# A change to a kernel

A Trainium2 kernel in raw Bass for eight cores. Each change is traced through the code before it is run; then its result is given, and at the end why.

## The inputs

The reference program's inputs, by name, type and shape, before any split over the cores:

~~~text
L0_attn_x: float32 [4, 2048, 2048]
L0_attn_w_qkv: float32 [2048, 6144]
L0_attn_w_g: float32 [2048, 2048]
L0_attn_w_proj: float32 [2048, 2048]
L0_attn_gn_weight: float32 [2048]
L0_attn_gn_bias: float32 [2048]
L0_ffn_simple_bias: float32 [2048]
L0_ffn_w_down: float32 [32, 2048]
L0_ffn_w_up: float32 [2048, 32]
L0_ffn_w_router: float32 [3, 2048]
L0_ffn_ln1_scale: float32 [2048]
L0_ffn_ln1_bias: float32 [2048]
L0_ffn_wq: float32 [2048, 2048]
L0_ffn_wk: float32 [2048, 2048]
L0_ffn_wv: float32 [2048, 2048]
L0_ffn_wo: float32 [2048, 2048]
L0_ffn_ln2_scale: float32 [2048]
L0_ffn_ln2_bias: float32 [2048]
L0_ffn_w_ff1: float32 [8192, 2048]
L0_ffn_w_ff2: float32 [2048, 8192]
~~~

## The kernel

This version passes the check below. Parts that the changes do not touch are left out, as marked.

~~~python
import numpy as np
import ml_dtypes
from contextlib import ExitStack
import concourse.bass as bass
import concourse.mybir as mybir
from concourse import bacc
from concourse.bass_utils import run_bass_kernel_spmd
F32 = mybir.dt.float32
BF16 = mybir.dt.bfloat16
I32 = mybir.dt.int32
U32 = mybir.dt.uint32
AF = mybir.ActivationFunctionType
ALU = mybir.AluOpType
AX = mybir.AxisListType
P = 128
BFDT = ml_dtypes.bfloat16
C = 2048
# ... lines 18 to 24 stand in the diff
U_F1, U_F2, U_WD, U_N = 160, 224, 288, 289
F_VEC, F_IOTA, F_EYE, F_ONE, F_KCOL, F_B, F_EPS, F_EPS1, F_TINY, F_N = \
    0, 96, 608, 736, 864, 880, 881, 882, 883, 884
GNW, GNB, LN1S, LN1B, LN2S, LN2B = range(6)
# ... lines 29 to 32 left out
class Role:
    def __init__(self, left, own, parts):
        self.L, self.OT = left, own
        self.TT = left + own
        self.OWN, self.TK = own * P, self.TT * P
        self.own_ch, self.all_ch = chunks(self.OWN), chunks(self.TK)
        self.ranges = []
        t0 = 0
        for n in parts:
            self.ranges.append((t0, n, t0 * P, n * P))
            t0 += n
        self.NR = len(parts)
        self.range_of = [r for r, (t, n, _, _) in enumerate(self.ranges) for _ in range(n)]
# ... lines 46 to 52 left out
    def plan_s0(self):
        L, TT = self.L, self.TT
        it = []
        def v(p, t):
            it.append(("V", p, t))
            if 1 <= t <= L:
                it.append(("S", p, t - 1))
        nv = 0
        for t in range(TT):
            it.append(("T", t))
# ... lines 63 to 65 left out
            else:
                if 1 <= t <= L:
                    it.append(("K", 0, t - 1))
# ... lines 69 to 74 left out
        for p in range(1, 4):
            for t in range(L):
                it.append(("K", p, t))
# ... lines 78 to 83 left out
    def plan_pieces(self):
# ... lines 85 to 91 left out
        nt = len(own_ch)
# ... lines 93 to 114 left out
        step = 1 if self.L else 2
        for st in range(self.OT):
# ... lines 117 to 127 left out
    def plan_ffn(self):
# ... lines 129 to 161 left out
        for h in range(H):
            big = [x for x in ph[h + 1] if x[0] in ("FK", "FV")]
            T = 4 * len(big)
# ... lines 165 to 171 left out
    def plan_units(self):
        L, TT = self.L, self.TT
        un, self.umap = [], {}
# ... lines 175 to 197 left out
        for ct in range(CT):
# ... lines 199 to 228 left out
        for ct in range(CT):
            add(("WO", ct), U_WO + ct, s[k % 8], ("wo", (ct, self.NR - 1)))
            k += 1
        for q in range(4):
            for i in range(16):
                add(("F1", q * 16 + i), U_F1 + q * 16 + i, s[k % 8], ("f1", (q * 16 + i, self.NR - 1)))
                k += 1
            for ct in range(CT):
                add(("F2", q, ct), U_F2 + q * 16 + ct, s[k % 8], ("f2", (q, ct, self.NR - 1)))
                k += 1
        self.units = un
        def after(m):
            u = max(self.umap[x[:2]] for x in self.pieces[:m + 1] if x[0] in ("K", "Q", "G"))
            return u + 8
        ex = {}
        ex.setdefault(after(self.pidx[("R1",)]), []).append(("wup",))
        for st in range(self.OT):
# ... lines 246 to 248 left out
            ex.setdefault(after(m), []).append(("slot", st))
        self.extra = ex
        f1 = [(f, r) for r in range(self.NR) for f in range(4)]
        f1 += [(f, r) for f in range(4, 16) for r in range(self.NR)]
        self.ff = [("F1", f, r) for f, r in f1]
        for q in range(4):
            if q:
                self.ff += [("F1", f, r) for f in range(q * 16, q * 16 + 16) for r in range(self.NR)]
# ... lines 257 to 262 stand in the diff
        self.full, self.known = False, {}
        self.now = {}
    def up(self, sem, key, n=1):
        self.now[sem] = self.now.get(sem, 0) + n
        self.known[sem, key] = self.now[sem]
        return n
    def at(self, sem, key):
        return self.known[sem, key] if self.full else 1
# ... lines 271 to 277 left out
class Mem:
    def __init__(self, nc, tag):
        self.nc, self.tag, self.top = nc, tag, 16512
        self.peak = 0
    def new(self, name, shape, dtype):
        n = 1
        for s in shape[1:]:
            n *= s
        b = n * (2 if dtype == BF16 else 4)
        b = (b + 31) // 32 * 32
        t = self.nc.alloc_sbuf_tensor_at(self.tag + name, list(shape), dtype, offset=self.top)
        self.top += b
        self.peak = max(self.peak, self.top)
        assert self.top <= 229344, (name, self.top)
        return t
class Bufs:
    def __init__(self, nc, r, tag, ps):
        m = Mem(nc, tag)
        L, OT, TT, OWN, TK = r.L, r.OT, r.TT, r.OWN, r.TK
        self.ps = ps
        self.cf = m.new("cf", [P, F_N], F32)
# ... lines 299 to 309 left out
        self.m2 = m.new("m2", [P, 2, 16], BF16)
# ... lines 311 to 313 left out
        self.sb6 = m.new("sb6", [P, 4, 8], F32)
        self.idf = m.new("idf", [P, OT], F32)
        self.val = m.new("val", [P, OT], F32)
# ... lines 317 to 325 stand in the diff
        rtop = m.top
# ... lines 327 to 333 stand in the diff
        z1 = m.top
        self.v = m.new("v", [P, OT, C], BF16)
        z2 = m.top
        self.yn = m.new("yn", [P, CT, OWN], BF16)
        z3 = m.top
        m.top = z2
        self.xb = [m.new(f"xb{i}", [P, C], F32) for i in range(3)]
        m.top = z3
# ... lines 342 to 350 left out
        self.xt = [m.new(f"xt{i}", [P, C], BF16) for i in range(2)]
        end = m.top
        m.top = xt
        self.w0 = m.new("w0", [P, C], F32)
        m.top = end
        self.wr = m.new("wr", [P, 2, C], F32)
        m.top = z3b
        self.kb = [m.new(f"kb{i}", [P, OWN], BF16) for i in range(2)]
        self.qb = [m.new(f"qb{i}", [P, OWN], BF16) for i in range(2)]
# ... lines 360 to 363 left out
        self.st = [m.new(f"st{i}", [P, P], BF16) for i in range(2)]
# ... lines 365 to 367 left out
        self.tab = [m.new(f"tab{1 - i}", [P, 4, OWN], BF16) for i in range(2)][::-1]
        m.top = z3
        self.posb = m.new("posb", [P, OWN], F32)
        z3d = m.top
        self.lrm = m.new("lrm", [P, OWN], BF16)
        self.wup = m.new("wup", [P, C], BF16)
        self.rsb = m.new("rsb", [P, OWN], F32)
        gap = m.top
        self.mkr = m.new("mkr", [P, OWN], BF16)
        assert m.top <= zs
        m.top = zs
# ... lines 379 to 384 left out
        self.m1 = m.new("m1", [P, P], BF16)
        self.xg = [m.new(f"xg{i}", [P, C], BF16) for i in range(2)]
        m.top = z1
        self.stg = m.new("stg", [P, C], F32)
        m.top = z1
        self.xs = m.new("xs", [P, CT, OWN], BF16)
        m.top = zs
        self.z = [m.new(f"z{i}", [P, 512], BF16) for i in range(2)]
        self.g = [m.new(f"g{i}", [P, 512], BF16) for i in range(2)]
        m.top = gap
        self.sx = m.new("sx", [P, 512], BF16)
        self.so = [m.new(f"so{i}", [P, 512], BF16) for i in range(1)]
        assert m.top <= zs
        m.top = z3e
        self.so += [m.new(f"so{i}", [P, 512], BF16) for i in range(1, 3)]
        self.xp = [m.new(f"xp{i}", [P, 512], F32) for i in range(3)]
        self.xnp = [m.new(f"xnp{i}", [P, 512], BF16) for i in range(3)]
        self.yo = [m.new(f"yo{i}", [P, 512], F32) for i in range(3)]
        m.top = z2
        self.q = m.new("q", [P, H, OWN], BF16)
        m.top = z1
# ... lines 406 to 408 left out
        self.fk = [m.new(f"fk{i}", [P, TK], BF16) for i in range(2)]
        self.c = [m.new(f"c{i}", [P, OWN], F32) for i in range(2)]
        assert m.top <= z2
# ... lines 412 to 416 left out
        if L:
            assert m.top <= z2
# ... lines 419 to 422 left out
        m.top = x0
        self.x2 = m.new("x2", [P, CT, OWN], F32)
        assert m.top <= z2
        m.top = z2
        self.x2n = m.new("x2n", [P, CT, OWN], BF16)
        m.top = z3
        self.h = m.new("h", [P, 16, OWN], BF16)
        m.top = z3 + 4 * OWN * 2
        self.xr = [m.new(f"xr{i}", [P, OWN], BF16) for i in range(3)]
        self.xc = [m.new(f"xc{i}", [P, W], BF16) for i in range(3)]
        self.xq = [m.new(f"xq{i}", [P, W], BF16) for i in range(3)]
        self.ms = m.new("ms", [P, OWN], F32)
        self.rv = m.new("rv", [P, OWN], F32)
# ... lines 436 to 445 stand in the diff
        self.r, self.b, self.d, self.s, self.c = r, b, d, s, c
    def slot(self, key):
        return self.r.units[self.r.umap[key]][1]
    def wsem(self, key):
        return "w%d" % self.slot(key)
    def fvec(self, k, ct):
        return self.b.cf[:, F_VEC + k * CT + ct:F_VEC + k * CT + ct + 1]
    def fcol(self, k):
        return self.b.cf[:, k:k + 1]
    def bf(self, bank):
        return self.b.ps[bank][:].bitcast(BF16)
    def freed(self, m):
        kind = self.r.pieces[m][0]
        if kind in ("K", "Q"):
            return "pfd", m
        if kind in ("G", "MK", "RR", "PB", "PR"):
# ... lines 462 to 465 left out
    def pe_s0(self, pe):
        r, b, s, c = self.r, self.b, self.s, self.c
        eye = b.cb[:, B_EYE:B_EYE + P]
        pe.wait_ge(s["cst"], c.at("cst", 1))
        pe.wait_ge(s["pz"], c.at("pz", 7))
        for x in r.s0:
            kind, t = x[0], x[-1]
            if kind == "T":
# ... lines 474 to 476 left out
                for k in range(8):
                    i = pe.transpose(self.bf(6)[:, k * P:(k + 1) * P],
                                     b.xt[t % 2][:, k * P:(k + 1) * P], eye)
# ... lines 480 to 482 left out
                for k in range(8):
                    i = pe.transpose(self.bf(7)[:, k * P:(k + 1) * P],
                                     b.xt[t % 2][:, (k + 8) * P:(k + 9) * P], eye)
# ... lines 486 to 556 left out
    def dve_group(self, dve, n):
        r, b, s, c = self.r, self.b, self.s, self.c
        kind, p, t = r.groups[n]
        ps = b.ps[n % 4]
        dve.wait_ge(s["g"], c.at("g", n))
        if kind == "K":
# ... lines 563 to 570 left out
            dve.tensor_tensor(b.tl[0][:], ps[:], cos, op=ALU.mult).then_inc(s["dve"], c.up("dve", ("dk", (n, 0))))
            dve.tensor_tensor(b.tl[1][:].rearrange(half, two=2, e=64),
                              ps[:].rearrange(half, two=2, e=64)[:, :, ::-1, :],
                              sin.rearrange(half, two=2, e=64),
                              op=ALU.mult).then_inc(s["dve"], c.up("dve", ("dk", (n, 1))))
# ... lines 576 to 581 left out
        dve.tensor_reduce(red, ps3, axis=AX.X, op=ALU.add).then_inc(s["dve"], c.up("dve", ("dk", (n, 0))))
# ... lines 583 to 591 left out
        dve.scalar_tensor_tensor(dst.rearrange("p (h e) -> p h e", e=P),
                                 red.unsqueeze(2).broadcast_to([P, 4, P]), -1.0 / P, ps3,
                                 op0=ALU.mult, op1=ALU.add).then_inc(s["ge"], c.up("ge", n))
# ... lines 595 to 603 left out
    def dve_s0(self, dve):
# ... lines 605 to 609 left out
        nt = seq.index(("T", r.TT - 1)) + 1
# ... lines 611 to 620 left out
        for x in seq[:nt]:
            if x[0] == "T":
                t = x[1]
                dve.wait_ge(s["rs"], c.at("rs", t))
                dve.tensor_scalar(b.nm[:, t:t + 1], b.mv[:, t, 0:1], b.rs[:, t:t + 1], -1.0,
                                  op0=ALU.mult, op1=ALU.mult).then_inc(s["nm"], c.up("nm", t))
# ... lines 627 to 629 left out
                dve.tensor_copy(b.xn[:, 8:16, t * P:(t + 1) * P],
                                self.bf(7).rearrange("p (a n) -> p a n", n=P)
                                ).then_inc(s["td"], c.up("td", t))
            elif x[0] != "S":
# ... lines 634 to 636 left out
        dve.tensor_tensor(b.lv[:], b.rs[:], b.rs[:], op=ALU.mult).then_inc(s["rp0"], c.up("rp0", 2))
        first, k = n, 0
        while n < len(r.groups):
# ... lines 640 to 649 left out
        while k < 2 * r.OT:
# ... lines 651 to 653 left out
        m0, m1, m2 = b.mk[:, 0, :], b.mk[:, 1, :], b.mk[:, 2, :]
        ta, tb, tc = b.mt[:, 0, :], b.mt[:, 1, :], b.mt[:, 2, :]
        dve.wait_ge(s["rt"], c.at("rt", 2 * r.OT - 1))
        dve.tensor_scalar(ta, d1, 0.0, None, op0=ALU.is_ge).then_inc(s["dve"], c.up("dve", ("dm", 0)))
        dve.tensor_scalar(tb, d2, 0.0, None, op0=ALU.is_ge).then_inc(s["dve"], c.up("dve", ("dm", 1)))
        dve.tensor_tensor(tc, d2, d1, op=ALU.is_ge).then_inc(s["dve"], c.up("dve", ("dm", 2)))
        dve.wait_ge(s["dve"], c.at("dve", ("dm", 2)))
        dve.tensor_tensor(m0, ta, tb, op=ALU.mult).then_inc(s["dve"], c.up("dve", ("dm", 3)))
        dve.wait_ge(s["dve"], c.at("dve", ("dm", 3)))
        dve.tensor_tensor(ta, m0, tc, op=ALU.mult).then_inc(s["dve"], c.up("dve", ("dm", 4)))
# ... lines 664 to 672 stand in the diff
        for (t0, nt, _, _) in r.ranges:
            dve.memset(b.mt[:, 0, t0:t0 + 1], 0.0).then_inc(s["dve"], c.up("dve", ("dm", k)))
            k += 1
            for o in range(t0 + 1, t0 + nt):
                dve.wait_ge(s["dve"], c.at("dve", ("dm", k - 1)))
                dve.tensor_tensor(b.mt[:, 0, o:o + 1], b.mt[:, 0, o - 1:o], m2[:, o - 1:o],
                                  op=ALU.add).then_inc(s["dve"], c.up("dve", ("dm", k)))
                k += 1
        dve.wait_ge(s["dve"], c.at("dve", ("dm", k - 1)))
        for i, (t0, nt, _, _) in enumerate(r.ranges):
            e = t0 + nt - 1
            dve.tensor_tensor(b.ml[:, i:i + 1], b.mt[:, 0, e:e + 1], m2[:, e:e + 1],
                              op=ALU.add).then_inc(s["dve"], c.up("dve", ("dm", k)))
            k += 1
        dve.tensor_copy(b.m2[:, 1, 0:r.OT], b.mt[:, 0, :]).then_inc(s["dve"], c.up("dve", ("dm", "end")))
# ... lines 688 to 700 left out
    def sp_s0(self, sp):
        r, b, d, s, c = self.r, self.b, self.d, self.s, self.c
        xa = d["x_all"].rearrange("(t p) c -> t p c", p=P)
        rows = d["xn_rows"].rearrange("(t p) c -> t p c", p=P)
        for t in range(3):
            if t == 1:
                sp.dma_start(out=b.cf[:], in_=d["cf"]).then_inc(s["cst"], c.up("cst", 0, 16))
# ... lines 708 to 721 left out
        if r.L:
            while nk < 3:
# ... lines 724 to 743 left out
        sp.dma_start(out=b.w0[:], in_=d["wr"][0:1, :].partition_broadcast(P)
                     ).then_inc(s["wr"], c.up("wr", 2, 16))
# ... lines 746 to 757 left out
    def pe_s1(self, pe):
        r, b, s, c = self.r, self.b, self.s, self.c
        eye = b.cb[:, B_EYE:B_EYE + P]
# ... lines 761 to 766 left out
        for m, x in enumerate(r.pieces):
# ... lines 768 to 781 left out
            elif kind == "R1":
                pe.wait_ge(s["dve"], c.at("dve", ("dm", "end")))
# ... lines 784 to 788 left out
            elif kind == "R2":
                t0, nt, _, _ = r.ranges[x[1]]
                pe.wait_ge(s["dve"], c.at("dve", ("d6", 3)))
                for j in range(nt):
                    pe.wait_ge(s["oh"], c.at("oh", t0 + j))
# ... lines 794 to 798 left out
            elif kind in ("PB", "PR", "RR"):
                if kind == "RR":
                    t0, nt = r.all_ch[x[1]][0] // P, r.all_ch[x[1]][1] // P
                else:
                    t0, nt, _, _ = r.ranges[x[1]]
# ... lines 804 to 836 left out
    def pe_scores(self, pe, a, eye):
        r, b, s, c = self.r, self.b, self.s, self.c
        h, cc = divmod(a, r.NCH)
        ps, col = b.ps[3 + a % 2], cc * 256
        kb, qb = b.kb[h % 2], b.qb[h % 2]
        pe.wait_ge(s["rot"], c.at("rot", r.pidx[("Q", h, col // 512)]))
# ... lines 843 to 854 left out
    def pe_values(self, pe, a):
        r, b, s, c = self.r, self.b, self.s, self.c
        h, cc = divmod(a, r.NCH)
        y, col = b.ps[5 + a % 2], cc * 256
# ... lines 859 to 946 left out
    def dve_s1(self, dve):
# ... lines 948 to 950 left out
        for m, x in enumerate(r.pieces):
# ... lines 952 to 955 left out
            if m in r.at_sc:
# ... lines 957 to 962 left out
                dve.tensor_tensor(b.sc[a % 2][:], b.ps[3 + a % 2][:, 0:384], mask,
                                  op=ALU.mult).then_inc(s["mk"], c.up("mk", a))
# ... lines 965 to 973 left out
            if m in r.at_e2:
# ... lines 975 to 977 left out
                dve.tensor_tensor(b.yn[:, h, cc * 256:cc * 256 + 256], b.ps[5 + a % 2][:, 0:256],
                                  b.ln[a % 2][:], op=ALU.mult).then_inc(s["yn"], c.up("yn", a))
# ... lines 980 to 992 left out
            elif kind == "R1":
                dve.wait_ge(s["pc"], c.at("pc", m))
                dve.wait_ge(s["dve"], c.at("dve", ("dm", "end")))
                dve.tensor_scalar(b.nreg[:, 0:r.NR], ps[:, 32:32 + r.NR], 1.0, None,
                                  op0=ALU.max).then_inc(s["dve"], c.up("dve", ("nr", 0)))
                dve.scalar_tensor_tensor(b.slc[:], ps[:, 0:r.OT], 1.0e4, b.mk[:, 2, :], op0=ALU.add,
                                         op1=ALU.mult).then_inc(s["pfx"], c.up("pfx", m))
# ... lines 1000 to 1027 left out
    def dve_ahead(self, dve, m):
        r, b, s, c = self.r, self.b, self.s, self.c
        kind, i = r.pieces[m][0], r.pieces[m][-1]
        if kind in ("PB", "PR", "RR"):
            if kind == "RR":
                t0, nt, col = r.all_ch[i][0] // P, r.all_ch[i][1] // P, b.rp
                dve.wait_ge(s["act"], c.at("act", ("rp", 1)))
            else:
                t0, nt = r.ranges[i][0:2]
                col = b.idf if kind == "PB" else b.rsl
# ... lines 1038 to 1041 left out
            for k in range(nt):
                dve.tensor_scalar(b.dg[k][:], b.cf[:, F_EYE:F_EYE + P], col[:, t0 + k:t0 + k + 1],
                                  None, op0=ALU.mult).then_inc(s["dg"], c.up("dg", (m, k)))
        elif kind == "R2":
            t0, nt, _, w = r.ranges[i]
# ... lines 1047 to 1049 left out
            for j in range(nt):
                dve.tensor_scalar(b.oh[j][:, 0:w], b.cf[:, F_IOTA:F_IOTA + w],
                                  b.slc[:, t0 + j:t0 + j + 1], None,
                                  op0=ALU.is_equal).then_inc(s["oh"], c.up("oh", t0 + j))
        elif kind == "MK":
# ... lines 1055 to 1057 left out
            for k in range(cw // P):
# ... lines 1059 to 1061 left out
                dve.tensor_scalar(b.m1[:], b.cb[:, B_A1:B_A1 + P], b.mk[:, 1, o:o + 1], None,
                                  op0=ALU.mult).then_inc(s["dve"], c.up("dve", ("dw", (m, k))))
                dve.wait_ge(s["dve"], c.at("dve", ("dw", (m, k))))
                dve.scalar_tensor_tensor(b.mw[k][:], b.cb[:, B_A0:B_A0 + P], b.mk[:, 0, o:o + 1],
                                         b.m1[:], op0=ALU.mult, op1=ALU.add
                                         ).then_inc(s["mw"], c.up("mw", (m, k)))
    def dve_rotate(self, dve, m, x):
        r, b, s, c = self.r, self.b, self.s, self.c
        kind, h, ch = x
        ps = b.ps[m % 3]
        c0, cw = r.own_ch[ch]
# ... lines 1073 to 1080 left out
        dve.tensor_tensor(t1[:, 0:cw], ps[:, 0:cw], tab[:, k, c0:c0 + cw],
                          op=ALU.mult).then_inc(s["dve"], c.up("dve", ("dr", (m, 0))))
        dve.tensor_tensor(t2[0:64, 0:cw], ps[64:128, 0:cw], tab[64:128, k + 1, c0:c0 + cw],
                          op=ALU.mult).then_inc(s["dve"], c.up("dve", ("dr", (m, 1))))
        dve.tensor_tensor(t2[64:128, 0:cw], ps[0:64, 0:cw], tab[0:64, k + 1, c0:c0 + cw],
                          op=ALU.mult).then_inc(s["pfd"], c.up("pfd", m))
# ... lines 1087 to 1089 left out
    def dve_slots(self, dve, m, k):
        r, b, s, c = self.r, self.b, self.s, self.c
        t0, nt, _, w = r.ranges[k]
        ps = b.ps[m % 3]
# ... lines 1094 to 1096 left out
        dve.tensor_copy(b.sb6[:, 0:nt, 0:6], ps[:, 0:nt * 8].rearrange("p (a n) -> p a n", n=8)[:, :, 0:6]
                        ).then_inc(s["pfx"], c.up("pfx", m))
        dve.wait_ge(s["pfx"], c.at("pfx", m))
        def col(i):
            return b.sb6[:, 0:nt, i:i + 1]
        def to(t):
# ... lines 1103 to 1126 stand in the diff
        lc = len(r.own_ch) - 1
        for h in range(H):
            t = "tab%d" % (h % 2)
            if h < 2:
# ... lines 1131 to 1135 left out
            sp.dma_start(out=b.tab[h % 2][:], in_=d["tabf"][h][:, 0:4 * r.OWN].rearrange(
                "p (k n) -> p k n", k=4)).then_inc(s[t], c.up(t, h, 16))
        sp.wait_ge(s["dve"], c.at("dve", ("slc", 0)))
        for k, row in enumerate((32, 64)):
            sp.dma_start(out=b.stg[row:row + 1, :], in_=d["sbias"]).then_inc(s["sbr"], c.up("sbr", k, 16))
        self.sp_slots(sp)
    def sp_slots(self, sp):
# ... lines 1143 to 1146 left out
        for k in range(4):
            sp.dma_start(out=d["xs"][:, k * 4 * r.OWN:(k + 1) * 4 * r.OWN].rearrange(
                "p (a n) -> p a n", n=r.OWN), in_=b.xs[:, k * 4:k * 4 + 4, :]
# ... lines 1150 to 1177 left out
    def act_s3(self, act):
        r, b, s, c = self.r, self.b, self.s, self.c
        N = 4 * r.OT
        todo = self.norm_steps()
        k = 0
        for n in range(N):
# ... lines 1184 to 1187 left out
            while k < len(todo) * (n + 1) // N:
# ... lines 1189 to 1191 left out
            if n >= 3:
                act.wait_ge(s["so%d" % (n % 3)], c.at("so%d" % (n % 3), n - 3))
                act.wait_ge(s["sgd"], c.at("sgd", n - 3))
            act.activation(b.so[n % 3][:], b.ps[n % 3][:], AF.Copy).then_inc(s["scp"], c.up("scp", n))
    def dve_s3(self, dve):
        r, b, s, c = self.r, self.b, self.s, self.c
        N = 4 * r.OT
        todo = self.norm_steps()
        k = 0
        for n in range(N):
            x = n % 3
            dve.wait_ge(s["u"], c.at("u", n))
# ... lines 1204 to 1211 stand in the diff
            dve.wait_ge(s["scp"], c.at("scp", n))
            dve.wait_ge(s["gl"], c.at("gl", n))
            if n:
                dve.wait_ge(s["yd"], c.at("yd", n - 1))
            dve.tensor_tensor(b.sx[:], b.so[x][:], b.g[n % 2][:], op=ALU.mult
# ... lines 1217 to 1220 left out
            dve.tensor_tensor(b.yo[x][:], b.xp[x][:], b.sx[:], op=ALU.add
                              ).then_inc(s["yd"], c.up("yd", n))
    def norm_steps(self):
        r = self.r
        st = []
        for c0, cw in r.all_ch:
            st += [("t", ct, c0, cw) for ct in range(CT)]
        return [("s", ct, 0, r.OWN) for ct in range(CT)] + st
    def dve_norm(self, dve, k, x):
        r, b, s, c = self.r, self.b, self.s, self.c
        kind, ct, c0, cw = x
# ... lines 1232 to 1238 left out
        dve.scalar_tensor_tensor(t, t, self.fvec(LN1S, ct), sc, op0=ALU.mult, op1=ALU.mult
# ... lines 1240 to 1242 left out
        kind, ct, c0, cw = x
# ... lines 1244 to 1246 left out
    def sp_s3(self, sp):
        r, b, d, s, c = self.r, self.b, self.d, self.s, self.c
        N = 4 * r.OT
        def load(n):
            p, t = divmod(n, r.OT)
# ... lines 1252 to 1255 left out
            sp.dma_start(out=b.xnp[x][:], in_=d["xn_rows"][t * P:(t + 1) * P, p * 512:(p + 1) * 512]
                         ).then_inc(s["xl%d" % x], c.up("xl%d" % x, ("n", n), 16))
            sp.dma_start(out=b.xp[x][:], in_=d["x_all"][(r.L + t) * P:(r.L + t + 1) * P,
                                                       p * 512:(p + 1) * 512]
                         ).then_inc(s["xl%d" % x], c.up("xl%d" % x, n, 16))
        for n in range(min(3, N)):
            load(n)
        for n in range(N):
            p, t = divmod(n, r.OT)
            x = n % 3
            sp.wait_ge(s["scp"], c.at("scp", n))
            sp.dma_start(out=d["s_rows"][t * P:(t + 1) * P, p * 512:(p + 1) * 512], in_=b.so[x][:]
                         ).then_inc(s["so%d" % x], c.up("so%d" % x, n, 16))
# ... lines 1269 to 1275 left out
    def pe_regs(self, pe):
# ... lines 1277 to 1279 left out
        for k in range(r.NR):
            val = pe.value_load(b.nreg[0:1, k:k + 1], min_val=1, max_val=r.ranges[k][3])
# ... lines 1282 to 1301 left out
    def act_q(self, act):
        r, b, s, c = self.r, self.b, self.s, self.c
        for n in range(H * r.NR):
# ... lines 1305 to 1307 left out
            act.activation(b.q[:, h, c0:c0 + cw], b.ps[5 + n % 3][:, 0:cw], AF.Copy,
                           scale=float(P) ** -0.5).then_inc(s["qe"], c.up("qe", n))
# ... lines 1310 to 1363 left out
    def rows_landed(self, e):
        s, c = self.s, self.c
        N = 4 * self.r.OT
        for x in range(3):
            n = max(q for q in range(N) if q % 3 == x)
            e.wait_ge(s["so%d" % x], c.at("so%d" % x, n))
            e.wait_ge(s["out%d" % x], c.at("out%d" % x, n))
# ... lines 1371 to 1379 left out
    def pe_tile(self, pe, ti, ones):
# ... lines 1381 to 1399 left out
        _, _, c0, cw = r.ranges[k]
# ... lines 1401 to 1410 left out
        end = j == r.key_tiles[k] - 1
# ... lines 1412 to 1414 left out
        pe.matmul(self.width(b.ps[6 + g % 2][:, 0:cw], k), ones, p, start=(j == 0),
                  stop=end).then_inc(s["fa"], c.up("fa", ti))
# ... lines 1417 to 1432 left out
    def act_s4(self, act):
# ... lines 1434 to 1437 left out
        for what, x in self.ffn_steps():
# ... lines 1439 to 1443 left out
            if what == "begin":
                if x[0] == "QN":
# ... lines 1446 to 1449 left out
                    if e >= 2:
                        act.wait_ge(s["fp"], c.at("fp", r.fidx[("QN",) + divmod(e - 2, r.NR)]))
# ... lines 1452 to 1456 left out
            if x[0] == "FK":
# ... lines 1458 to 1461 left out
                if e >= 2:
                    act.wait_ge(s["fp"], c.at("fp", r.fidx[("KN",) + divmod(e - 2, nk)]))
# ... lines 1464 to 1498 left out
        cw = r.ranges[k][3]
# ... lines 1500 to 1543 left out
    def dve_tile(self, dve, ti):
# ... lines 1545 to 1557 left out
        if 0 <= tm < H * r.TL and self.masked(tm % r.TL):
# ... lines 1559 to 1563 left out
            dve.scalar_tensor_tensor(p, b.posb[:, c0:c0 + cw],
                                     b.cf[:, F_KCOL + o:F_KCOL + o + 1], p, op0=ALU.is_ge,
                                     op1=ALU.mult).then_inc(s["msk"], c.up("msk", tm))
# ... lines 1567 to 1573 left out
        _, _, c0, cw = r.ranges[k]
        g = h * r.NR + k
        dve.wait_ge(s["rd"], c.at("rd", g))
        dve.tensor_tensor(b.q[:, h, c0:c0 + cw], b.ps[4 + g % 2][:, 0:cw], b.rd[g % 2][:, 0:cw],
                          op=ALU.mult).then_inc(s["cx"], c.up("cx", g))
    def pe_s5(self, pe):
        r, b, s, c = self.r, self.b, self.s, self.c
        mean = b.cb[:, B_MEANC:B_MEANC + P]
        NR = r.NR
        pe.wait_ge(s["cx"], c.at("cx", H * NR - 1))
        steps = [(ct, k) for ct in range(CT) for k in range(NR)]
        for n, (ct, k) in enumerate(steps):
# ... lines 1586 to 1601 left out
        ct, k = divmod(n, r.NR)
        cw = r.ranges[k][3]
# ... lines 1604 to 1610 left out
    def act_s5(self, act):
        r, b, s, c = self.r, self.b, self.s, self.c
        NR = r.NR
        for n in range(CT * NR):
            ct, k = divmod(n, NR)
            _, _, c0, cw = r.ranges[k]
            x2 = b.x2[:, ct, c0:c0 + cw]
# ... lines 1618 to 1620 left out
            act.activation(b.xc[n % 3][:, 0:cw], x2, AF.Copy).then_inc(s["xc"], c.up("xc", n))
            act.activation(b.xq[n % 3][:, 0:cw], x2, AF.Square).then_inc(s["xq"], c.up("xq", n))
        for k in range(NR):
# ... lines 1624 to 1629 left out
            for ct in range(CT):
                n = k * CT + ct
                act.wait_ge(s["tb"], c.at("tb", n))
# ... lines 1633 to 1635 left out
    def dve_s5(self, dve):
        r, b, s, c = self.r, self.b, self.s, self.c
        NR = r.NR
# ... lines 1639 to 1649 left out
        for k in range(NR):
# ... lines 1651 to 1655 left out
            dve.tensor_tensor(rv, ms, ms, op=ALU.mult).then_inc(s["dve"], c.up("dve", ("vm", (k, 1))))
            dve.wait_ge(s["dve"], c.at("dve", ("vm", (k, 1))))
            dve.tensor_tensor(rv, b.ps[5 + k][:, 0:cw], rv, op=ALU.subtract).then_inc(s["vr"], c.up("vr", k))
        for k in range(NR):
# ... lines 1660 to 1662 left out
            for ct in range(CT):
                n = k * CT + ct
                ta, tb = b.ta[n % 2][:, 0:cw], b.tb[n % 2][:, 0:cw]
                dve.tensor_tensor(ta, b.x2[:, ct, c0:c0 + cw], ms, op=ALU.subtract
# ... lines 1667 to 1670 left out
                dve.tensor_tensor(tb, ta, rv, op=ALU.mult).then_inc(s["tb"], c.up("tb", n))
    def sp_s5(self, sp):
        r, b, d, s, c = self.r, self.b, self.d, self.s, self.c
        for ct in range(CT):
# ... lines 1675 to 1679 left out
            sp.dma_start(out=b.xr[ct % 3][:], in_=d["xs"][:, ct * r.OWN:(ct + 1) * r.OWN]
                         ).then_inc(s[x], c.up(x, ct, 16))
    def pe_s6(self, pe):
        r, b, s, c = self.r, self.b, self.s, self.c
        eye = b.cb[:, B_EYE:B_EYE + P]
        pe.wait_ge(s["vr"], c.at("vr", r.NR - 1))
        for n, x in enumerate(r.ff):
# ... lines 1687 to 1704 left out
                    rhs = b.h[:, kt, c0:c0 + cw]
                i = pe.matmul(self.width(ps[:, 0:cw], k), wt[:, kt * P:(kt + 1) * P],
                              self.width(rhs, k), start=(kt == 0), stop=(kt == CT - 1))
            if x[0] == "F1":
# ... lines 1709 to 1728 stand in the diff
    def act_s6(self, act):
        r, b, s, c = self.r, self.b, self.s, self.c
        for n, x in enumerate(r.ff):
            k = x[-1]
            _, _, c0, cw = r.ranges[k]
            if x[0] == "F1":
                act.wait_ge(s["f1"], c.at("f1", (x[1], k)))
# ... lines 1736 to 1746 stand in the diff
        for n, x in enumerate(r.ff):
            if x[0] == "F1":
                continue
            k = x[-1]
            _, _, c0, cw = r.ranges[k]
            x2 = b.x2[:, x[2], c0:c0 + cw]
            dve.wait_ge(s["f2"], c.at("f2", x[1:]))
# ... lines 1754 to 1783 stand in the diff
            w = "w%d" % slot
# ... lines 1785 to 1797 stand in the diff
            pool.wait_ge(s["dve"], c.at("dve", ("slc", 0)))
            pool.memset(b.wup[:], 0.0).then_inc(s["wz"], c.up("wz", 0))
            pool.wait_ge(s["wz"], c.at("wz", 0))
            pool.dma_start(out=b.wup[0:32, :], in_=d["wupT"]).then_inc(s["wup"], c.up("wup", 0, 16))
            return
        st = x[1]
# ... lines 1804 to 1809 left out
        if st >= 2:
            pool.wait_ge(s["pc"], c.at("pc", r.pidx[("TS", st - 2, 1)]))
        pool.indirect_dma_start(
# ... lines 1813 to 1846 stand in the diff
        self.pe_s3(pe)
        self.pe_q(pe)
        self.pe_s4(pe)
# ... lines 1850 to 1866 left out
    def sp(self, sp):
        r, s, c = self.r, self.s, self.c
        self.sp_s0(sp)
        self.sp_s1(sp)
        self.sp_s3(sp)
        self.sp_s5(sp)
# ... lines 1873 to 1880 stand in the diff
    nc = bacc.Bacc("TRN2", target_bir_lowering=False)
    with ExitStack() as es:
        def inp(n, shape, dt=F32):
            return nc.dram_tensor(n, shape, dt, kind="ExternalInput").ap()
        def tmp(n, shape, dt=BF16):
            return nc.dram_tensor(n, shape, dt, kind="Internal").ap()
        d = {
            "x_all": inp("x_all", [2048, C]), "wu": inp("wu", [U_N, P, C]),
            "cf": inp("cf", [P, F_N]), "cb": inp("cb", [P, B_N], BF16),
            "tabf": inp("tabf", [H, P, 4 * 1280], BF16),
            "tabk": inp("tabk", [4, 10, P, 2, 512], BF16),
            "wr": inp("wr", [3, C]), "wupT": inp("wupT", [32, C]), "sbias": inp("sbias", [1, C]),
# ... lines 1893 to 1899 stand in the diff
        bodies = [Body(r, Bufs(nc, r, t, ps), d, s, cn)
                  for r, t, cn in zip(ROLES, ("a_", "b_"), counts)]
        block = es.enter_context(nc.Block())
# ... lines 1903 to 1946 left out
def unit_cols(w):
    n = w.shape[1] // P
    return w.reshape(CT, P, n, P).transpose(2, 1, 0, 3).reshape(n, P, C)
def unit_rows(w):
    return w.reshape(4, 4, P, 4, 512).transpose(3, 0, 2, 1, 4).reshape(16, P, C)
# ... lines 1952 to 1976 left out
def tables(role):
# ... lines 1978 to 1990 left out
    co, si = cs(own)
# ... lines 1992 to 1998 left out
    if role.L:
        left = np.arange(role.L * P, dtype=np.float64)
        co, si = cs(left)
# ... lines 2002 to 2005 left out
def const_f(inp):
    cf = np.zeros((P, F_N), np.float32)
# ... lines 2008 to 2015 left out
    cf[[32, 64], F_B] = 1.0
# ... lines 2017 to 2023 left out
    up = (np.arange(P)[:, None] <= np.arange(P)[None, :])
# ... lines 2025 to 2048 left out
    for core in range(8):
# ... lines 2050 to 2060 left out
    for core in range(8):
# ... lines 2062 to 2064 left out
~~~

## The check

Each version is built for the chip and then run in the instruction-level simulator with its race detector on. The run must end, and the outputs must be finite and agree with the reference within bounds. A version can fail by a data race, a semaphore race, a deadlock, NaN or inf, wrong values, a read of memory that it has not written, or a refusal by the build. The simulator fills memory that was never written with NaN and refuses most reads of bytes that still belong to an earlier tile.

## Change 1, to the kernel above

~~~diff
--- before.py
+++ after.py
@@ -18,7 +18,7 @@
 CT = 16
 H = 16
 EPS = 1e-5
-SKIP = 1.0e6
+BACK = [(0, 8), (8, 12), (12, 16)]
 LOG_EXP = "natural_log_exp_and_others"
 U_RV, U_RKT, U_PJ, U_FV = 0, 16, 32, 48
 U_RK, U_RQ, U_G, U_FQ, U_FK, U_WO = 64, 80, 96, 112, 128, 144
@@ -257,6 +257,11 @@
             for ct in range(CT):
                 self.ff += [("F2", q, ct, r) for r in range(self.NR)]
         self.ffidx = {x: n for n, x in enumerate(self.ff)}
+        step = (self.OT + 3) // 4
+        self.back_at = {}
+        for st in range(self.OT):
+            self.back_at.setdefault(8 + st // step, []).append((0, st))
+            self.back_at.setdefault(12 + st // step, []).append((1, st))
 ROLES = [Role(0, 10, [4, 3, 3]), Role(10, 6, [3, 3])]
 class Count:
     def __init__(self):
@@ -317,9 +322,8 @@
         self.rsl = m.new("rsl", [P, OT], F32)
         self.id4 = m.new("id4", [P, OT], F32)
         self.gx = m.new("gx", [P, OT], U32)
-        self.xi = m.new("xi", [P, 4, OT], U32)
-        self.si = m.new("si", [P, 4, OT], U32)
-        self.oi = m.new("oi", [P, 4, OT], U32)
+        self.oi = m.new("oi", [P, 3, OT], U32)
+        self.kp = m.new("kp", [P, OT], F32)
         self.kmx = m.new("kmx", [P, 2, 4], F32)
         self.kma = m.new("kma", [P, 2], F32)
         self.ring = [m.new(f"ring{i}", [P, C], BF16) for i in range(8)]
@@ -327,7 +331,8 @@
         self.R = m.new("R", [P, TK], F32)
         end = m.top
         m.top = rtop
-        self.yt = [m.new(f"yt{i}", [P, 512], F32) for i in range(2)]
+        self.sgb = [m.new(f"sgb{i}", [P, OWN], BF16) for i in range(2)]
+        assert m.top <= end
         m.top = end
         x0 = m.top
         self.xn = m.new("xn", [P, CT, TK], BF16)
@@ -436,10 +441,13 @@
         self.ta = [m.new(f"ta{i}", [P, W], F32) for i in range(2)]
         self.tb = [m.new(f"tb{i}", [P, W], BF16) for i in range(2)]
         m.top = z2
-        self.sgb = m.new("sgb", [P, 4, OWN], BF16)
-        self.xo = [m.new(f"xo{i}", [P, 512], F32) for i in range(OT)]
-        self.sv = [m.new(f"sv{i}", [P, 512], BF16) for i in range(OT)]
+        self.sv = [m.new(f"sv{i}", [P, C], BF16) for i in range(OT)]
         assert m.top <= z3
+        m.top = x0
+        self.sgb += [m.new(f"sgb{i}", [P, OWN], BF16) for i in range(2, 8)]
+        self.y = []
+        while m.top + 4096 <= x0 + 8 * OWN * 4 and len(self.y) < 6:
+            self.y.append(m.new(f"y{len(self.y)}", [P, 1024], F32))
         self.peak = m.peak
 class Body:
     def __init__(self, r, b, d, s, c):
@@ -664,9 +672,9 @@
         dve.wait_ge(s["dve"], c.at("dve", ("dm", 4)))
         dve.tensor_tensor(m1, tc, ta, op=ALU.subtract).then_inc(s["dve"], c.up("dve", ("dm", 5)))
         dve.wait_ge(s["dve"], c.at("dve", ("dm", 5)))
-        dve.tensor_tensor(tb, m0, m1, op=ALU.add).then_inc(s["dve"], c.up("dve", ("dm", 6)))
+        dve.tensor_tensor(b.kp[:], m0, m1, op=ALU.add).then_inc(s["dve"], c.up("dve", ("dm", 6)))
         dve.wait_ge(s["dve"], c.at("dve", ("dm", 6)))
-        dve.tensor_scalar(m2, tb, -1.0, 1.0, op0=ALU.mult, op1=ALU.add).then_inc(s["dve"], c.up("dve", ("dm", 7)))
+        dve.tensor_scalar(m2, b.kp[:], -1.0, 1.0, op0=ALU.mult, op1=ALU.add).then_inc(s["dve"], c.up("dve", ("dm", 7)))
         dve.wait_ge(s["dve"], c.at("dve", ("dm", 7)))
         dve.tensor_copy(b.m2[:, 0, 0:r.OT], m2).then_inc(s["dve"], c.up("dve", ("dm", 8)))
         k = 9
@@ -1103,24 +1111,24 @@
             return t[:, t0:t0 + nt].unsqueeze(2)
         dve.tensor_tensor(to(b.idf), col(0), col(1), op=ALU.add).then_inc(s["dve"], c.up("dve", ("dx", (k, 0))))
         dve.tensor_tensor(to(b.rsl), col(3), col(4), op=ALU.add).then_inc(s["dve"], c.up("dve", ("dx", (k, 1))))
-        dve.tensor_scalar(to(b.val), col(2), -SKIP, SKIP, op0=ALU.mult,
+        dve.tensor_scalar(to(b.val), col(2), -1.0, 1.0, op0=ALU.mult,
                           op1=ALU.add).then_inc(s["dve"], c.up("dve", ("dx", (k, 2))))
         dve.wait_ge(s["dve"], c.at("dve", ("dx", (k, 1))))
         dve.tensor_tensor(to(b.rsl), to(b.rsl), col(5), op=ALU.add).then_inc(s["dve"], c.up("dve", ("dx", (k, 3))))
         dve.tensor_copy(b.gx[:, t0:t0 + nt], b.idf[:, t0:t0 + nt]).then_inc(s["dve"], c.up("dve", ("dx", (k, 4))))
-        for g in range(4):
-            i4 = b.id4[:, t0:t0 + nt]
-            if g:
-                dve.wait_ge(s["dve"], c.at("dve", ("dx", (k, "i", g - 1))))
-            dve.tensor_scalar(i4, b.idf[:, t0:t0 + nt], 4.0, float(g), op0=ALU.mult,
-                              op1=ALU.add).then_inc(s["dve"], c.up("dve", ("dx", (k, "q", g))))
-            dve.wait_ge(s["dve"], c.at("dve", ("dx", (k, "q", g))))
-            dve.tensor_copy(b.si[:, g, t0:t0 + nt], i4).then_inc(s["dve"], c.up("dve", ("dx", (k, "s", g))))
-            dve.tensor_scalar(b.xi[:, g, t0:t0 + nt], i4, float(r.L * P * 4), None,
-                              op0=ALU.add).then_inc(s["dve"], c.up("dve", ("dx", (k, "x", g))))
-            dve.tensor_tensor(b.oi[:, g, t0:t0 + nt], i4, b.val[:, t0:t0 + nt],
-                              op=ALU.add).then_inc(s["dve"], c.up("dve", ("dx", (k, "i", g))))
-        dve.wait_ge(s["dve"], c.at("dve", ("dx", (k, "i", 3))))
+        v = b.val[:, t0:t0 + nt]
+        dve.wait_ge(s["dve"], c.at("dve", ("dx", (k, 2))))
+        dve.scalar_tensor_tensor(v, b.cf[:, F_KCOL + t0:F_KCOL + t0 + nt], float(r.OWN), v, op0=ALU.add,
+                                 op1=ALU.mult).then_inc(s["dve"], c.up("dve", ("dx", (k, 5))))
+        dve.wait_ge(s["dve"], c.at("dve", ("dx", (k, 5))))
+        i4 = b.id4[:, t0:t0 + nt]
+        dve.tensor_tensor(i4, b.idf[:, t0:t0 + nt], v, op=ALU.add).then_inc(s["dve"], c.up("dve", ("dx", (k, 6))))
+        dve.wait_ge(s["dve"], c.at("dve", ("dx", (k, 6))))
+        for g, (ct0, ct1) in enumerate(BACK):
+            per = CT // (ct1 - ct0)
+            dve.tensor_scalar(b.oi[:, g, t0:t0 + nt], i4, float(per), float(ct0 // (ct1 - ct0)), op0=ALU.mult,
+                              op1=ALU.add).then_inc(s["dve"], c.up("dve", ("dx", (k, "i", g))))
+        dve.wait_ge(s["dve"], c.at("dve", ("dx", (k, "i", len(BACK) - 1))))
         dve.engine_nop().then_inc(s["dve"], c.up("dve", ("ix", k)))
     def sp_s1(self, sp):
         r, b, d, s, c = self.r, self.b, self.d, self.s, self.c
@@ -1204,8 +1212,9 @@
             dve.wait_ge(s["xl%d" % x], c.at("xl%d" % x, n))
             if n >= 2:
                 dve.wait_ge(s["gl"], c.at("gl", n - 2))
-            dve.tensor_tensor(b.z[n % 2][:], b.ps[3 + n % 2][:], b.xnp[x][:],
-                              op=ALU.add).then_inc(s["z"], c.up("z", n))
+            st = n % r.OT
+            dve.scalar_tensor_tensor(b.z[n % 2][:], b.xnp[x][:], b.kp[:, st:st + 1], b.ps[3 + n % 2][:],
+                                     op0=ALU.mult, op1=ALU.add).then_inc(s["z"], c.up("z", n))
             while k < len(todo) * (n + 1) // N:
                 self.dve_norm(dve, k, todo[k])
                 k += 1
@@ -1709,20 +1718,22 @@
                 i.then_inc(s["f1"], c.up("f1", (x[1], k)))
             else:
                 i.then_inc(s["f2"], c.up("f2", (x[1], x[2], k)))
-            if x[0] == "F2" and x[1] == 3 and k == r.NR - 1 and x[2] % 4 == 0 and x[2]:
-                self.pe_back(pe, x[2] // 4 - 1, eye)
-        self.pe_back(pe, 3, eye)
-    def pe_back(self, pe, g, eye):
-        r, b, s, c = self.r, self.b, self.s, self.c
+            if x[0] == "F2" and x[1] == 3 and k == r.NR - 1:
+                for g, st in r.back_at.get(x[2], []):
+                    self.pe_back(pe, g, st, eye)
         for st in range(r.OT):
-            n = g * r.OT + st
-            pe.wait_ge(s["sl7"], c.at("sl7", (g * 4 + 3, r.range_of[st])))
-            if n >= 2:
-                pe.wait_ge(s["yb"], c.at("yb", n - 2))
-            for q in range(4):
-                i = pe.transpose(self.bf(6 + n % 2)[:, q * P:(q + 1) * P],
-                                 b.sgb[:, q, st * P:(st + 1) * P], eye)
-            i.then_inc(s["tb7"], c.up("tb7", n))
+            self.pe_back(pe, 2, st, eye)
+    def pe_back(self, pe, g, st, eye):
+        r, b, s, c = self.r, self.b, self.s, self.c
+        n = g * r.OT + st
+        ct0, ct1 = BACK[g]
+        pe.wait_ge(s["sl7"], c.at("sl7", (ct1 - 1, r.range_of[st])))
+        if n >= 2:
+            pe.wait_ge(s["y7"], c.at("y7", n - 2))
+        for ct in range(ct0, ct1):
+            i = pe.transpose(self.bf(6 + n % 2)[:, (ct - ct0) * P:(ct - ct0 + 1) * P],
+                             b.sgb[ct % 8][:, st * P:(st + 1) * P], eye)
+        i.then_inc(s["tb7"], c.up("tb7", n))
     def gfreed(self, n):
         x = self.r.ff[n]
         return ("ge1", n) if x[0] == "F1" else ("f2e", n)
@@ -1736,11 +1747,12 @@
                 act.activation(b.h[:, x[1] % 16, c0:c0 + cw], b.ps[n % 6][:, 0:cw],
                                AF.Gelu_apprx_tanh).then_inc(s["ge1"], c.up("ge1", n))
             elif x[1] == 3:
-                g, q = divmod(x[2], 4)
                 act.wait_ge(s["f2e"], c.at("f2e", n))
-                if g:
-                    act.wait_ge(s["tb7"], c.at("tb7", (g - 1) * r.OT + r.ranges[k][0] + r.ranges[k][1] - 1))
-                act.activation(b.sgb[:, q, c0:c0 + cw], b.x2[:, x[2], c0:c0 + cw],
+                if x[2] >= 8:
+                    act.wait_ge(s["tb7"], c.at("tb7", r.ranges[k][0] + r.ranges[k][1] - 1))
+                elif x[2] >= 2:
+                    act.wait_ge(s["sl7"], c.at("sl7", (x[2] // 2 - 1, r.NR - 1)))
+                act.activation(b.sgb[x[2] % 8][:, c0:c0 + cw], b.x2[:, x[2], c0:c0 + cw],
                                AF.Silu).then_inc(s["sl7"], c.up("sl7", (x[2], k)))
     def dve_s6(self, dve):
         r, b, s, c = self.r, self.b, self.s, self.c
@@ -1754,30 +1766,31 @@
             if x[1]:
                 dve.wait_ge(s["f2e"], c.at("f2e", r.ffidx[("F2", x[1] - 1, x[2], k)]))
             dve.tensor_tensor(x2, b.ps[n % 6][:, 0:cw], x2, op=ALU.add).then_inc(s["f2e"], c.up("f2e", n))
-            if x[1] == 3 and k == r.NR - 1 and x[2] % 4 == 0 and x[2]:
-                self.dve_back(dve, x[2] // 4 - 1)
-        self.dve_back(dve, 3)
-    def dve_back(self, dve, g):
-        r, b, s, c = self.r, self.b, self.s, self.c
+            if x[1] == 3 and k == r.NR - 1:
+                for g, st in r.back_at.get(x[2], []):
+                    self.dve_back(dve, g, st)
         for st in range(r.OT):
-            n = g * r.OT + st
-            dve.wait_ge(s["tb7"], c.at("tb7", n))
-            dve.wait_ge(s["io%d" % st], c.at("io%d" % st, ("in", g)))
-            y = b.yt[n % 2]
-            if n >= 2:
-                dve.wait_ge(s["y7"], c.at("y7", n - 2))
-            dve.tensor_tensor(y[:], self.bf(6 + n % 2)[:, 0:512], b.sv[st][:],
-                              op=ALU.mult).then_inc(s["yb"], c.up("yb", n))
-            dve.wait_ge(s["yb"], c.at("yb", n))
-            dve.tensor_tensor(b.xo[st][:], b.xo[st][:], y[:], op=ALU.add).then_inc(s["y7"], c.up("y7", n))
+            self.dve_back(dve, 2, st)
+    def dve_back(self, dve, g, st):
+        r, b, s, c = self.r, self.b, self.s, self.c
+        n = g * r.OT + st
+        ct0, ct1 = BACK[g]
+        w = (ct1 - ct0) * P
+        nb = len(b.y)
+        dve.wait_ge(s["tb7"], c.at("tb7", n))
+        dve.wait_ge(s["sv"], c.at("sv", r.OT - 1))
+        if n >= nb:
+            dve.wait_ge(s["yo%d" % (n % nb)], c.at("yo%d" % (n % nb), n - nb))
+        dve.tensor_tensor(b.y[n % nb][:, 0:w], self.bf(6 + n % 2)[:, 0:w], b.sv[st][:, ct0 * P:ct1 * P],
+                          op=ALU.mult).then_inc(s["y7"], c.up("y7", n))
     def pool_units(self, pool):
         r, b, d, s, c = self.r, self.b, self.d, self.s, self.c
         last = {}
         for u, (src, slot, rel) in enumerate(r.units):
             for x in r.extra.get(u, []):
                 self.pool_extra(pool, x)
-            if u == r.umap[("F2", 3, 10)]:
-                self.pool_fetch(pool, 0)
+            if u == r.umap[("F2", 3, 8)]:
+                self.pool_rows(pool)
             if slot in last:
                 f = last[slot]
                 pool.wait_ge(s[f[0]], c.at(*f))
@@ -1785,13 +1798,15 @@
             key = [k for k, v in r.umap.items() if v == u][0]
             pool.dma_start(out=b.ring[slot][:], in_=d["wu"][src]).then_inc(s[w], c.up(w, key, 16))
             last[slot] = rel
-        self.rows = pool.to_reg(r.OWN * 4 - 1)
-        for g in range(4):
-            self.pool_store(pool, g)
-            if g < 3:
-                self.pool_fetch(pool, g + 1)
-        for st in range(r.OT):
-            pool.wait_ge(s["io%d" % st], c.at("io%d" % st, ("out", 3)))
+        for g in range(len(BACK)):
+            for st in range(r.OT):
+                self.pool_store(pool, g, st)
+        self.stored(pool)
+    def stored(self, e):
+        r, b, s, c = self.r, self.b, self.s, self.c
+        N, nb = len(BACK) * r.OT, len(b.y)
+        for x in range(nb):
+            e.wait_ge(s["yo%d" % x], c.at("yo%d" % x, max(n for n in range(N) if n % nb == x)))
     def pool_extra(self, pool, x):
         r, b, d, s, c = self.r, self.b, self.d, self.s, self.c
         if x[0] == "wup":
@@ -1813,34 +1828,27 @@
             out=b.xg[st % 2][:], out_offset=None, in_=d["xn_rows"][0:r.OWN, :],
             in_offset=bass.IndirectOffsetOnAxis(ap=b.gx[:, st:st + 1], axis=0)
         ).then_inc(s[g], c.up(g, st, 16))
-    def pool_fetch(self, pool, g):
+    def pool_rows(self, pool):
         r, b, d, s, c = self.r, self.b, self.d, self.s, self.c
-        if g == 0:
-            pool.wait_ge(s["f1"], c.at("f1", (63, r.NR - 1)))
-            for x in range(3):
-                n = max(q for q in range(4 * r.OT) if q % 3 == x)
-                pool.wait_ge(s["so%d" % x], c.at("so%d" % x, n))
-                pool.wait_ge(s["out%d" % x], c.at("out%d" % x, n))
+        pool.wait_ge(s["f1"], c.at("f1", (63, r.NR - 1)))
+        self.rows_landed(pool)
         for st in range(r.OT):
-            if g:
-                pool.wait_ge(s["io%d" % st], c.at("io%d" % st, ("out", g - 1)))
             pool.indirect_dma_start(
-                out=b.xo[st][:], out_offset=None, in_=d["x_all"][0:r.TK, :].rearrange("t (k n) -> (t k) n", n=512),
-                in_offset=bass.IndirectOffsetOnAxis(ap=b.xi[:, g, st:st + 1], axis=0)
-            ).then_inc(s["io%d" % st], c.up("io%d" % st, ("x", g), 16))
-            pool.indirect_dma_start(
-                out=b.sv[st][:], out_offset=None, in_=d["s_rows"][0:r.OWN, :].rearrange("t (k n) -> (t k) n", n=512),
-                in_offset=bass.IndirectOffsetOnAxis(ap=b.si[:, g, st:st + 1], axis=0)
-            ).then_inc(s["io%d" % st], c.up("io%d" % st, ("in", g), 16))
-    def pool_store(self, pool, g):
+                out=b.sv[st][:], out_offset=None, in_=d["s_rows"][0:r.OWN, :],
+                in_offset=bass.IndirectOffsetOnAxis(ap=b.gx[:, st:st + 1], axis=0)
+            ).then_inc(s["sv"], c.up("sv", st, 16))
+    def pool_store(self, pool, g, st):
         r, b, d, s, c = self.r, self.b, self.d, self.s, self.c
-        for st in range(r.OT):
-            pool.wait_ge(s["y7"], c.at("y7", g * r.OT + st))
-            pool.indirect_dma_start(
-                out=d["out"][0:r.OWN, :].rearrange("t (k n) -> (t k) n", n=512),
-                out_offset=bass.IndirectOffsetOnAxis(ap=b.oi[:, g, st:st + 1], axis=0),
-                in_=b.xo[st][:], in_offset=None, bounds_check=self.rows, oob_is_err=False
-            ).then_inc(s["io%d" % st], c.up("io%d" % st, ("out", g), 16))
+        n = g * r.OT + st
+        ct0, ct1 = BACK[g]
+        w = (ct1 - ct0) * P
+        y = "yo%d" % (n % len(b.y))
+        pool.wait_ge(s["y7"], c.at("y7", n))
+        pool.indirect_dma_start(
+            out=d["out"].rearrange("t (k n) -> (t k) n", n=w),
+            out_offset=bass.IndirectOffsetOnAxis(ap=b.oi[:, g, st:st + 1], axis=0),
+            in_=b.y[n % len(b.y)][:, 0:w], in_offset=None, compute_op=ALU.add
+        ).then_inc(s[y], c.up(y, n, 16))
     def pe(self, pe):
         self.pe_s0(pe)
         self.pe_s1(pe)
@@ -1873,8 +1881,7 @@
         for x in range(3):
             n = max(q for q in range(4 * r.OT) if q % 3 == x)
             sp.wait_ge(s["out%d" % x], c.at("out%d" % x, n))
-        for st in range(r.OT):
-            sp.wait_ge(s["io%d" % st], c.at("io%d" % st, ("out", 3)))
+        self.stored(sp)
     def pool(self, pool):
         self.pool_units(pool)
 def program(counts):
@@ -1893,7 +1900,7 @@
             "role": inp("role", [1, 1], I32),
             "xn_rows": tmp("xn_rows", [1280, C]), "s_rows": tmp("s_rows", [1280, C]),
             "xs": tmp("xs_rows", [P, CT * 1280]),
-            "out": nc.dram_tensor("out_own", [1280, C], F32, kind="ExternalOutput").ap(),
+            "out": nc.dram_tensor("out_own", [2560, C], F32, kind="ExternalOutput").ap(),
         }
         ps = [es.enter_context(nc.psum_tensor(f"ps{k}", [P, 512], F32)) for k in range(8)]
         s = Sems(nc, es)
~~~

### Trace

1. Hunks in order.
- `BACK` replaces `SKIP`: output channel groups of 8, 4 and 4 tiles.
- `back_at` schedules groups 0 and 1 from `ct` 8 and 12.
- `xi` and `si` go, `oi` shrinks to 3 planes, `kp` is added.
- `sgb[0:2]` go over `R`; `sv` becomes full rows over `z2`; `sgb[2:8]` and the `y` tiles go over `x2`.
- The mask sum goes into `kp`.
- `dve_slots` computes destination rows of 0 to 2·OWN−1.
- `z` gains a factor `kp`.
- `pe_back`, `act_s6` and `dve_back` use `tb7`, `sl7`, `y7`, `sv` and `yo*`, with banks 6 and 7.
- Pool gathers `sv` once and scatters with `compute_op=ALU.add`; `out` grows to 2560 rows.

2. `BACK` indices. For g=0, w=1024, per=2, offset 0//8=0. For g=1, w=512, per=4, offset 8//4=2. For g=2, offset 12//4=3. Viewed as `(t k) n`, these are columns 0–1023, 1024–1535 and 1536–2047. The groups are disjoint and cover a row.

3. `dve_slots`. `val` is 1−col(2), waited through `("dx", (k, 2))`; `v` is (KCOL+OWN)·val, waited at 5; `i4` is waited at 6; the last wait covers the three `oi` writes and the earlier `gx` copy, since `dve` counts up cumulatively. A valid slot keeps `idf`; an empty one goes to OWN+KCOL, provided that `idf` is 0 there. The filling of KCOL is left out; `is_ge` against `posb` uses it as a key index. For 10 tiles such an index reaches 1279, so the row reaches 2559, inside 2560.

4. `kp`. It is written by DVE at `("dm", 6)` and waited before `m2`. The later `scalar_tensor_tensor` has `xnp` in SBUF, a [P,1] fp32 scalar and one PSUM tensor. The PSUM page of the Trainium skill permits one PSUM tensor input, so the operands are legal.

5. `sv` space. OT·C·2 is 10·4096=40960 for role 0, and `yn` from z2 to z3 is 16·1280·2=40960. Role 1 gives 24576 on both sides. `assert m.top <= z3` holds. The gathers replace `x2n`, whose last readers are the F1 matmuls; `pool.wait_ge(s["f1"], c.at("f1", (63, r.NR - 1)))` closes that. All gathers increment one `sv`, but the only wait is for the total of 16·OT, which no partial set can reach.

6. `sgb[2:8]` over `x2`. An `x2` channel is OWN·4 bytes and an `sgb` tile OWN·2. Tiles 2 and 3 cover channel 0, tiles 4 and 5 channel 1, tiles 6 and 7 channel 2. Before writing at ct=2, ACT waits `sl7` (0, NR−1); at ct=4, (1, NR−1); at ct=6, (2, NR−1). Each channel has been read in all its ranges before it is covered. From ct=8, `tb7` of the last tile of the range releases the old columns: PE reads all eight tiles for that `st` before it increments. These reuses are ordered.

7. Is the cycle through Pool closed? In role 0, dve_back(0,6) runs after ct=10 and waits `yo0` for n=0, which Pool stores only after every unit load is issued. With eight ring slots the last unit, F2 ct=15, waits for the release of ct=7. PE has passed ct=7 by then. In role 1, with three `y` tiles, n=3 runs at ct=9, also past 7. `pool_rows` needs only F1 and s3 stores. No cycle appears.

8. `y` over `x2`, role 0. OWN=1280, so a channel is 5120 bytes. After six `sgb` tiles the offset from x0 is 6·2560=15360, and the limit is 8·5120=40960. Six tiles of 4096 fit:
- y0 15360–19456, y1 to 23552, y2 to 27648, y3 to 31744, y4 to 35840.
- y5 35840–39936.
Channel 7 of `x2` is 35840–40960, so y5 covers its columns 0–1023.

9. Does anything make DVE's write of y5 follow all ACT reads of channel 7? The write is dve_back(0,5), full width w=1024. Its wait is `tb7` n=5. PE's increment follows `pe.wait_ge(s["sl7"], c.at("sl7", (ct1 - 1, r.range_of[st])))`, with ct1−1=7. Ranges [4,3,3] put tiles 0–3 in range 0, 4–6 in range 1 and 7–9 in range 2, so `range_of[5]` is 1. In the `sl7` count that is 7·3+2=23. ACT's Silu for (7,2), count 24, reads `x2[:, 7, 896:1280]`, bytes 3584–5120 of the channel. y5 writes bytes 0–4096 of it. Columns 896–1023 are shared.

10. Could another edge give count 24? step=(10+3)//4=3, so (0,5) is issued after F2 ct=9, range 2. DVE's earlier waits there are on `f2`, `f2e`, `tb7` and `sv`. PE's printed release for an F2 bank is `("f2e", n)`, a DVE increment; the exact wait lines around the matmul are left out, but `gfreed` names no `sl7`. pe_back waits only `sl7` ≤ 23 through st=6, and `y7` n−2, also from DVE. The first `sl7` wait on range 2 is st=7. The waits in `pool_rows` before `sv` come from F1 and s3. ACT waits for `tb7` before (8,0), which delays ACT, not DVE. ACT is a separate queue, so (7,2) being next after (7,1) does not place it before a DVE write.

11. Lower tiles: y0 to y4 end at byte 35840, where channel 7 starts. `sl7` (7,0) from the in-order ACT queue implies channels 3–6 are read. Role 1: OWN=768, channels of 3072, y from 9216, three tiles ending at 21504, exactly the start of channel 7. Only role 0 has the overlap.

12. `pe_back` banks. Eight 128-column bf16 transposes fill 2048 bytes, one bank; alternate n use banks 6 and 7, and `y7` n−2 frees each before reuse. DVE reads after `tb7`. No collision.

13. Accumulating scatter. The s3 stores to `out` are waited in `rows_landed`, and each group touches its own columns, so no accumulate loses another group's bytes. The DMA page of the Trainium skill puts accumulate on GpSimd, where it is issued. Rows from OWN up are accumulated without a printed initial write; how an output starts out is not shown, so NaN there remains possible but unproved, and these scatters are issued after the y5 case can arise only in part.

14. The certain finding is the unordered pair in role 0: DVE's write of y5 against ACT's read of `x2` channel 7, columns 896–1023. A detector that follows ordering sees it on any schedule; values may well survive by timing. The untouched extra rows of `out` rank second. The forecast is a data race.

Verdict before the run: it fails with a data race (chance of passing: 15 in 100).

### Result

The version failed with a data race.

~~~text
RaceCondition: Single-core race (core 0)
WRITE(a_y5_221) without proper synchronization with prior op READ(a_x2_182) which is Activation instruction #1702, but this WRITE is only synchronized with Activation instructions through #1701.
Prior Instruction I-41085 : ACT Activation wait:S[s_sl7]>=9 out=[dt.bfloat16@a_sgb7_215_set+896:[[1280, 128], [1, 384]]] in=[dt.float32@a_x2_182_set+9856:[[20480, 128], [1, 384]], 0, 1, 0] func=ActivationFunctionType.Silu  update:S[s_sl7]++1
Current Instruction I-50701 : DVE TensorTensor wait:S[s_sv]>=160 out=[dt.float32@a_y5_221_set:[[1024, 128], [1, 1024]]] in=[dt.bfloat16@ps7_set:[[1024, 128], [1, 1024]], dt.bfloat16@a_sv5_205_set:[[2048, 128], [1, 1024]]] op=AluOpType.mult  update:S[s_y7]++1
~~~

## Trying a fix

Step 9 found this fault. The Activation #1702 read at `a_x2_182_set+9856` is channel 7 from column 896; the DVE write of `a_y5_221` is synchronized only through #1701. `dve_back` must wait for `sl7` at `(7, r.NR - 1)`; waiting there leaves the transposes free.

~~~diff
--- before.py
+++ after.py
@@ -1779,4 +1779,5 @@
         nb = len(b.y)
         dve.wait_ge(s["tb7"], c.at("tb7", n))
+        dve.wait_ge(s["sl7"], c.at("sl7", (7, r.NR - 1)))
         dve.wait_ge(s["sv"], c.at("sv", r.OT - 1))
         if n >= nb:
~~~

In role 0 the new wait asks for count 24, the Silu of (7, 2), so all reads of channel 7 precede every `y` write. That Silu needs only `f2e` of ct 7 and earlier `sl7` counts, which DVE has already allowed before its first `dve_back` at ct 8, so no cycle forms. No space changes. The remaining risk is a second fault in the accumulating scatters or in the extra rows of `out`, which the stop at y5 may have hidden. Chance of passing: 80 in 100.

The patched version passed the check.

The run confirms that the new wait closes the race and that no other fault shows in this check; the patched version was not run on a chip. It cures the fault with more order than needed: y0 to y4 and role 1 wait too. "leaves the transposes free" holds for the first two: later ones wait for `c.at("y7", n - 2)`. The `sl7` key in `pe_back` was another place.

## Why change 1 failed

The deciding rule comes from the code and the message: a write over reused bytes must follow every earlier read of those bytes, not just the reads of its own range. In the kernel before the change `yt`, `xo` and `sv` did not lie over `x2`, so no such wait was needed.

The architecture page of the Trainium skill calls unsynchronised access by independent engines a real hazard, so a chip could read overwritten values (not run).

The trace in hindsight. Steps 8 to 10 decided it, and they hold: the byte overlap, the count, then the search for another edge. Step 3 rested on a left-out fill of KCOL, and step 10 partly on left-out PE wait lines; the message confirms step 10's conclusion. Step 13's doubt about rows from OWN up, which have no printed initial write, applies to the patched version too; it did not fail the check there.

To carry over. When a new tile is placed over a buffer that is read in several column ranges, compute the byte overlap for each role and check that the write is ordered after the reads of every range that it overlaps, not only the range of its own tile.
